# A change to a kernel

A Trainium2 kernel in raw Bass. Each change is traced through the code before it is run; then its result is given, and at the end why.

## The inputs

From the reference program:

~~~python
kernel_name = 'mk_conv_seq_d4_conv_nchw1024_f5b9f1'
~~~

The reference program's inputs, by name, type and shape:

~~~text
x: float32 [2, 1024, 64, 64]
L0_conv_w1: float32 [256, 1024, 1, 1]
L0_conv_g1: float32 [256]
L0_conv_b1: float32 [256]
L0_conv_m1: float32 [256]
L0_conv_v1: float32 [256]
L0_conv_w_off: float32 [18, 256, 3, 3]
L0_conv_b_off: float32 [18]
L0_conv_w2: float32 [256, 256, 3, 3]
L0_conv_g2: float32 [256]
L0_conv_b2: float32 [256]
L0_conv_m2: float32 [256]
L0_conv_v2: float32 [256]
L0_conv_w3: float32 [1024, 256, 1, 1]
L0_conv_g3: float32 [1024]
L0_conv_b3: float32 [1024]
L0_conv_m3: float32 [1024]
L0_conv_v3: float32 [1024]
L1_conv_w1: float32 [256, 1024, 1, 1]
L1_conv_w2: float32 [256, 256, 3, 3]
L1_conv_w3: float32 [1024, 256, 1, 1]
L1_conv_scale1: float32 [256]
L1_conv_bias1: float32 [256]
L1_conv_scale2: float32 [256]
L1_conv_bias2: float32 [256]
L1_conv_scale3: float32 [1024]
L1_conv_bias3: float32 [1024]
L2_conv_w1: float32 [256, 1024, 1, 1]
L2_conv_gn1_scale: float32 [256]
L2_conv_gn1_bias: float32 [256]
L2_conv_w_off: float32 [27, 256, 3, 3]
L2_conv_b_off: float32 [27]
L2_conv_w2: float32 [256, 256, 3, 3]
L2_conv_gn2_scale: float32 [256]
L2_conv_gn2_bias: float32 [256]
L2_conv_w3: float32 [1024, 256, 1, 1]
L2_conv_gn3_scale: float32 [1024]
L2_conv_gn3_bias: float32 [1024]
L3_conv_w_conv1: float32 [256, 1024]
L3_conv_bn1_s: float32 [256]
L3_conv_bn1_b: float32 [256]
L3_conv_wq: float32 [256, 256]
L3_conv_bnq_s: float32 [256]
L3_conv_bnq_b: float32 [256]
L3_conv_wk: float32 [256, 256]
L3_conv_bnk_s: float32 [256]
L3_conv_bnk_b: float32 [256]
L3_conv_wv: float32 [256, 256]
L3_conv_bnv_s: float32 [256]
L3_conv_bnv_b: float32 [256]
L3_conv_pos_h: float32 [256, 3, 1]
L3_conv_pos_w: float32 [256, 1, 3]
L3_conv_bnatt_s: float32 [256]
L3_conv_bnatt_b: float32 [256]
L3_conv_w_conv3: float32 [1024, 256]
L3_conv_bn3_s: float32 [1024]
L3_conv_bn3_b: float32 [1024]
~~~

## The kernel

This version passes the check below. Parts that the changes do not touch are left out, as marked.

~~~python
from contextlib import ExitStack, contextmanager
import numpy as np
import concourse.bass as bass
from concourse import mybir
ALU = mybir.AluOpType
ACT = mybir.ActivationFunctionType
AX = mybir.AxisListType
F32 = mybir.dt.float32
U32 = mybir.dt.uint32
ds = bass.ds
P = 128
NB = 2
CIN, CB = 1024, 256
KI, KB = CIN // P, CB // P
H = W = 64
FR = H + 2
PIX = H * W
TP = 512
RT = TP // W
NT = PIX // TP
SUB = TP // P
NSUB = NT * SUB
TAPS = 9
# ... lines 24 to 28 left out
UNITS = TAPS * SUB
RING = 6
# ... lines 31 to 43 left out
COLUMN, NPAR = {}, 0
# ... lines 45 to 47 left out
PRIMED = {
    "tensor": {"A_mm": 4, "B0_tr": 2, "B2_tr": 2, "C0_tr": 2, "C0_mm": 2, "C2_tr": 2, "C2_mm": 2,
               "D_c3": 8, "H_lg": 4, "H_br": 4},
    "scalar": {"A_ev": 4, "B0_tev": 2, "B2_tev": 2, "C0_ev": 2, "C2_ev": 2, "C0_h": 2, "C2_d": 2,
               "D_mid": 2, "D_ev": 2, "F_ev": 8, "G_mid": 2, "G_qev": 4, "H_mid": 2},
    "vector": {"B0_of": 2, "B2_of": 2, "C0_cmb": 40, "C2_cmb": 40, "C0_rs": 8, "C2_bs": 2,
               "D_rs": 8, "D_bs": 2, "F_bs": 8, "G_rs": 8, "G_vev": 2, "H_rs": 8, "H_pv": 4, "H_sub": 4},
# ... lines 55 to 60 stand in the diff
            return ctx.enter_context(nc.sbuf_tensor(name, shape, dt))
        sems = {}
        def sem(name):
            if name not in sems:
                sems[name] = ctx.enter_context(nc.semaphore(name))
            return sems[name]
        def settle(e):
            e.sem_inc(sem(f"settled_{e.engine.name}"), 1)
        @contextmanager
        def pairs(e, n=NT):
# ... lines 71 to 76 stand in the diff
        x1 = nc.dram_tensor("x1", (NB, CIN, PIX), F32, kind="Internal").ap()
        x2 = nc.dram_tensor("x2", (NB, CIN, PIX), F32, kind="Internal").ap()
        x3 = nc.dram_tensor("x3", (NB, CIN, PIX), F32, kind="Internal").ap()
# ... lines 80 to 83 left out
        def tile_of(a, b, t):
            return a[b].rearrange("(k p) n -> p k n", p=P)[:, :, ds(t * TP, TP)]
        hp = sb("hp", [P, KB, FR, FR])
        hq = sb("hq", [P, KB, FR, FR])
        w1s = sb("w1s", [P, KI, CB])
        w2s = sb("w2s", [P, TAPS, KB, CB])
# ... lines 90 to 92 left out
        X = [sb("X0", [P, KI, TP]), sb("X1", [P, KI, TP])]
        mid = sb("mid", [P, KB, TP])
# ... lines 95 to 132 left out
        samp = view(arena, RING * 1024, 2, SUB, CB)
        sampT = view(arena, RING * 1024 + 2048, 2, KB, TP)
# ... lines 135 to 143 left out
        ps = ctx.enter_context(nc.psum_tensor("ps", [P, 8, TP], F32))
        acc_ps = ps[:, 6:8, :].rearrange("p a (s c) -> p (a s) c", c=CB)
# ... lines 146 to 148 left out
        DER = {1: (0, KB), 2: (4, KB), 3: (8, KI)}
        def bn0(i, m):
            at, n = DER[i]
            return der[:, at + m:at + m + 1], der[:, at + n + m:at + n + m + 1]
        def inner(frame, c, t):
            return frame[:, c, ds(t * RT + 1, RT), 1:W + 1]
        def shifted(frame, c, t, tap):
            return frame[:, c, ds(t * RT + tap // 3, RT), tap % 3:tap % 3 + W]
        def rows(ap):
            return ap.rearrange("p (r w) -> p r w", w=W)
# ... lines 159 to 163 left out
        def sbias(key, m):
            s, b = SCALE_BIAS[key]
            return col(s, m), col(b, m)
        TAIL3 = {"C0": lambda m: bn0(3, m), "D": lambda m: sbias("L1_3", m),
# ... lines 168 to 170 left out
        COEF_STEPS = {"B0": 17, "B2": 20}
        def taps(ap):
            return ap.rearrange("p (k h) -> p k h", k=TAPS)
        def taps_last(ap):
            return ap.rearrange("p (k h) -> p h k", k=TAPS)
# ... lines 176 to 187 stand in the diff
            prime(sp, "sync")
            for dst, src in ((par[:, :], params), (ident[:, :], ident_d), (headstrip[:, :], headstrip_d),
# ... lines 190 to 192 left out
                sp.dma_start(dst, src).then_inc(sem("s_const"), 16)
# ... lines 194 to 198 left out
            def load_tiles(src, b, ld, freed):
                for u in range(2):
                    sp.dma_start(X[u][:, :, :], tile_of(src, b, u)).then_inc(sem(ld + str(u)), 16)
# ... lines 202 to 243 left out
                sp.wait_ge(sem("C0_c1"), b * (2 * NT) + 2 * NT)
# ... lines 245 to 280 left out
        def _(pool):
# ... lines 282 to 294 left out
                        pool.wait_ge(sem(name + "_tr"), b * NT + t0 + u + 1)
# ... lines 296 to 298 left out
            def gathers(name, bname, b):
# ... lines 300 to 302 left out
                with pairs(pool) as t0:
                    g0 = b * NT + t0
                    for u in range(2):
                        pool.wait_ge(sem(name + "_cmb"), g0 * UNITS + u * UNITS + 4)
# ... lines 307 to 309 left out
                        for n in range(UNITS):
                            k, s = divmod(n, SUB)
                            pool.wait_ge(sem(name + "_cmb"), g0 * UNITS + u * UNITS + n + 41 - RING)
                            settle(pool)
                            nc.gpsimd.indirect_dma_start(
                                out=ring[:, n % RING, :, :].rearrange("p a b -> p (a b)"), out_offset=None,
                                in_=tab_rows,
                                in_offset=bass.IndirectOffsetOnAxis(
                                    ap=idxw[:, u, s * TAPS + k:s * TAPS + k + 1], axis=1))\
# ... lines 319 to 337 stand in the diff
                gathers("C0", "B0", b)
                for i in (1, 2, 3):
                    if i == 2:
                        windows("B2", hq, b)
                        gathers("C2", "B2", b)
# ... lines 343 to 353 left out
        def _(pe):
# ... lines 355 to 364 left out
            def conv3(m, bank, src):
                for c in range(KB):
                    mm = pe.matmul(ps[:, bank, :], w3s[:, c, m * P:(m + 1) * P], src(c),
                                   start=(c == 0), stop=(c == KB - 1))
                return mm
            def phase_b(name, frame, n, b):
                def turn_offsets(g0, u):
# ... lines 372 to 374 left out
                    for s in range(SUB):
                        tr = pe.transpose(ps[:, 6 + u, s * 32:s * 32 + n],
                                          spare[0:n, u, s * P:(s + 1) * P], ident[0:n, 0:n])
                    tr.then_inc(sem(name + "_pe"), 1)
                with pairs(pe) as t0:
                    g0 = b * NT + t0
                    for u in range(2):
                        pe.wait_ge(sem(name + "_win"), g0 + u + 1)
                        pe.wait_ge(sem(name + "_tev"), g0 + u + 1)
                        for s in range(SUB):
                            for c in range(KB):
                                tr = pe.transpose(
                                    ps[:, 2 * u + s // 2, (s % 2) * CB + c * P:(s % 2) * CB + (c + 1) * P],
                                    win[:, u, c, s * P:(s + 1) * P], ident[:, :])
                        tr.then_inc(sem(name + "_tr"), 1)
                        if u == 1:
                            turn_offsets(g0, 0)
                        for k in range(TAPS):
                            for c in range(KB):
                                mm = pe.matmul(ps[0:n, 4 + u, :], woffs[:, k, c, 0:n],
                                               shifted(frame, c, t0 + u, k), start=(k == 0 and c == 0),
# ... lines 396 to 423 stand in the diff
                    if m >= 4 or banks_busy:
                        pe.wait_ge(sem(name + "_rs"), g0 * KI + u * KI + m + 5)
                    conv3(m, banks[m % 4], lambda c: mid[:, c, :]).then_inc(sem(name + "_c3"), 1)
            def next_conv1(name, g0, u, bank):
                conv1(X[u], bank, lambda k: pe.wait_ge(sem(name + "_xo"), g0 * KI + u * KI + k + 1))\
                    .then_inc(sem(name + "_c1"), 2)
# ... lines 430 to 437 left out
            def logits(g, u, j):
                k, c = divmod(j, KB)
                m = 2 * HG if k == TAPS - 1 else P
# ... lines 441 to 447 stand in the diff
            def turn_logits(g):
                pe.wait_ge(sem("H_lt"), g * 3 + 3)
                for s in range(SUB):
                    for i in range(3):
                        m = P if i < 2 else 2 * HG
                        tr = pe.transpose(ps[:, s, i * P:i * P + m], logit[i][0:m, s * P:(s + 1) * P],
                                          ident[0:m, 0:m])
                    tr.then_inc(sem("H_px"), 1)
            def first(g, t, u):
                for j in range(KB * TAPS):
                    logits(g, u, j)
                turn_logits(g)
            def step(g, t, u, more):
# ... lines 461 to 476 stand in the diff
                pe.wait_ge(sem("H_rs"), b * (NT * KI) + 8)
                with pairs(pe) as t0:
                    g0 = b * NT + t0
                    for u in range(2):
                        pe.wait_ge(sem(f"A_ld{u}"), g0 * 8 + 16)
                        pe.wait_ge(sem("A_ev"), g0 * 2 + 2 * u + 2)
                        conv1(X[u], 2 * u).then_inc(sem("A_mm"), 2)
                pe.wait_ge(sem("w_B0"), b * 16 + 16)
                pe.wait_ge(sem("A_ev"), b * (2 * NT) + 2 * NT + 4)
                phase_b("B0", hp, NOFF[0], b)
# ... lines 487 to 500 stand in the diff
                with pairs(pe) as t0:
                    g0 = b * NT + t0
                    for u in range(2):
                        pe.wait_ge(sem("D_mid"), g0 * 2 + u * 2 + 2)
                        for k in range(TAPS):
                            for c in range(KB):
                                for m in range(KB):
                                    mm = pe.matmul(ps[:, 4 + m, :], w2s[:, k, c, m * P:(m + 1) * P],
                                                   shifted(hp, c, t0 + u, k), start=(k == 0 and c == 0),
                                                   stop=(k == TAPS - 1 and c == KB - 1))
                        mm.then_inc(sem("D_mm"), 2)
                        tail("D", g0, u, g0 * 2 + u * 2 + 4, True)
                        pe.wait_ge(sem("D_ev"), g0 * 2 + u * 2 + 2)
                        pe.wait_ge(sem("D_bs"), g0 * 2 + u * 2 + 2)
                        next_conv1("D", g0, u, 6)
                norm(1, b)
                pe.wait_ge(sem("w_B2"), b * 16 + 16)
                phase_b("B2", hq, NOFF[2], b)
# ... lines 519 to 530 stand in the diff
                with pairs(pe) as t0:
                    g0 = b * NT + t0
                    for u in range(2):
                        for m in range(KI):
                            pe.wait_ge(sem("F_ev"), g0 * KI + u * KI + m + 1)
                            pe.wait_ge(sem("F_bs"), g0 * KI + u * KI + m + 1)
                            conv3(m, m, lambda c: inner(hp, c, t0 + u)).then_inc(sem("F_mm"), 1)
                pe.wait_ge(sem("F_ev"), b * (NT * KI) + NT * KI + 8)
# ... lines 539 to 562 left out
        def _(act):
# ... lines 564 to 566 left out
            def turn_b(name, b):
                with pairs(act) as t0:
                    g0 = b * NT + t0
                    for u in range(2):
                        act.wait_ge(sem(name + "_tr"), g0 + u + 3)
                        act.wait_ge(sem(name + "_ttf"), g0 + u + 1)
                        for i in range(2):
                            last = nc.scalar.activation(
# ... lines 575 to 613 stand in the diff
                    last = nc.scalar.activation(frame[:, c, 1:H + 1, 1:W + 1], frame[:, c, 1:H + 1, 1:W + 1],
# ... lines 615 to 626 stand in the diff
                    keep_logits(g, i)
                exps(g)
# ... lines 629 to 651 stand in the diff
                    for u in range(2):
                        act.wait_ge(sem("A_mm"), g0 * 2 + 2 * u + 6)
                        for m in range(KB):
                            s, t = bn0(1, m)
# ... lines 656 to 676 stand in the diff
                        act.wait_ge(sem("D_mm"), g0 * 2 + u * 2 + 2)
                        act.wait_ge(sem("D_c3"), g0 * KI + u * KI + 8)
                        for m in range(KB):
# ... lines 680 to 686 stand in the diff
                                .then_inc(sem("D_ev"), 1)
                act.wait_ge(sem("D_ev"), b * (2 * NT) + 2 * NT + 2)
                normalise(1, hq, b)
                turn_b("B2", b)
# ... lines 691 to 704 stand in the diff
                with pairs(act) as t0:
                    g0 = b * NT + t0
                    for u in range(2):
                        act.wait_ge(sem("F_xf"), g0 + u + 1)
                        for m in range(KI):
                            act.wait_ge(sem("F_mm"), g0 * KI + u * KI + m + 1)
                            nc.scalar.activation(X[u][:, m, :], ps[:, m, :], ACT.Copy)\
                                .then_inc(sem("F_ev"), 1)
                        act.wait_ge(sem("F_ev"), g0 * KI + u * KI + KI + 8)
                        act.dma_start(tile_of(yb, b, t0 + u), X[u][:, :, :]).then_inc(sem(f"F_st{u}"), 16)
                act.wait_ge(sem("N_st"), b * 3 + 3)
# ... lines 716 to 722 stand in the diff
                            nc.scalar.activation(mid[:, m, :], ps[:, m, :], ACT.Relu, bias=t, scale=s)\
                                .then_inc(sem("G_mid"), 1)
                        for j in range(2):
                            for m in range(KB):
                                act.wait_ge(sem("G_qk"), g0 * 6 + u * 6 + 2 * j + m + 1)
                                s, t = sbias(("bnq", "bnk")[j], m)
                                dst = inner(hp, m, t0 + u) if j else rows(qb[:, m, ds((t0 + u) * TP, TP)])
                                nc.scalar.activation(dst, rows(ps[:, 2 + 2 * j + m, :]), ACT.Relu,
                                                     bias=t, scale=s).then_inc(sem("G_qev"), 1)
# ... lines 732 to 734 left out
        def _(dve):
            prime(dve, "vector")
            nc.vector.memset(arena[:, 0:TABLE // (P * 17)], 0.0).then_inc(sem("s_zero"), 1)
            nc.vector.memset(hp[:, :, :, :], 0.0).then_inc(sem("s_pads"), 1)
# ... lines 739 to 797 left out
            def offsets(name, li, n, b):
                with pairs(dve) as t0:
                    g0 = b * NT + t0
                    for u in range(2):
                        dve.wait_ge(sem(name + "_cm"), g0 + u + 1)
                        nc.vector.tensor_scalar(spare[0:n, u, :], ps[0:n, 4 + u, :], boffs[0:n, li:li + 1],
                                                None, ALU.add).then_inc(sem(name + "_ot"), 1)
                        dve.wait_ge(sem(name + "_pe"), g0 + u + 1)
                        nc.vector.tensor_copy(
# ... lines 807 to 849 stand in the diff
                def link(ins):
# ... lines 851 to 854 left out
                for c in range(n):
                    last = nc.vector.bn_aggr(mv[:, c, :], stats[:, c, :, :].rearrange("p t s -> p (t s)"))
                last.then_inc(sem("N_mv"), 1)
# ... lines 858 to 868 left out
                link(nc.vector.tensor_tensor(gns[:, 0, 0:n], gnt[:, 2, 0:n], par[:, sc:sc + n], ALU.mult))
                link(nc.vector.tensor_tensor(gnt[:, 3, 0:n], ps[:, 0, 0:n], gns[:, 0, 0:n], ALU.mult))
# ... lines 871 to 915 stand in the diff
                    product(g, t, u, j)
                less_max(g)
                sums(g)
# ... lines 919 to 964 stand in the diff
                with pairs(dve) as t0:
                    g0 = b * NT + t0
                    for u in range(2):
# ... lines 968 to 973 left out
                        for m in range(KB):
                            dve.wait_ge(sem("G_qk"), g0 * 6 + u * 6 + 4 + m + 1)
                            s, t = sbias("bnv", m)
                            nc.vector.tensor_scalar(inner(hq, m, t0 + u), rows(ps[:, 6 + m, :]), s, t,
                                                    ALU.mult, ALU.add).then_inc(sem("G_vev"), 1)
# ... lines 979 to 1038 left out
~~~

## The check

Each version is built for the chip and then run in the instruction-level simulator with its race detector on. The run must end, and the outputs must be finite and agree with the reference within bounds. A version can fail by a data race, a semaphore race, a deadlock, NaN or inf, wrong values, a read of memory that it has not written, or a refusal by the build. The simulator fills memory that was never written with NaN and refuses most reads of bytes that still belong to an earlier tile. The race detector takes semaphore waits and drains, with what follows from them, as order. Queue order serves between TensorE's matmuls and transposes, except in the row-tile case below; on another engine it does not order a compute instruction's write after an earlier compute instruction's read, whatever the distance. It also counts as data races, when nothing orders them, two engines on one PSUM bank and 32-partition quadrant, reads included; two matmuls from different row tiles of one tiling mode into one bank and quadrant; and two Pool instructions in which different Q7 cores both read or both write the same 16 partitions, the cores being counted from each operand's start partition. A wait on an engine's compute instruction covers its earlier compute instructions. Most reads of SBUF or PSUM bytes last written under another tensor's name are refused, padding included.

## Change 1, to the kernel above

~~~diff
--- before.py
+++ after.py
@@ -55,6 +55,18 @@
     "gpsimd": {"H_ac": 2},
     "sync": {"B0_ttf": 2, "B2_ttf": 2, "F_xf": 2},
 }
+class Tile:
+    def __init__(self, base, off=0, per=1):
+        self.base, self.off, self.per = base, off, per
+    def __sub__(self, n):
+        return Tile(self.base, self.off - n)
+    def next(self):
+        return Tile(self.base, self.off + 1)
+    def __mul__(self, per):
+        return Tile(self.base, self.off, per)
+    def __add__(self, n):
+        at = self.base * self.per if self.per > 1 else self.base
+        return at + (self.off * self.per + n)
 def build(nc, x, w1, w2, w3, woff, boff, wqkv, params, pos, ident_d, headstrip_d, gmat_d, grid_d, out):
     with ExitStack() as ctx:
         def sb(name, shape, dt=F32):
@@ -71,6 +83,11 @@
             settle(e)
             with e.Fori(0, n // 2) as i:
                 yield i * 2
+        @contextmanager
+        def once(e, b):
+            settle(e)
+            with e.Fori(0, 1) as i:
+                yield b * NT + i
         def prime(e, engine):
             for name, n in PRIMED[engine].items():
                 e.sem_inc(sem(name), n)
@@ -176,12 +193,23 @@
         def heads(ap, s):
             return ap[:, s, :].rearrange("p (a h) -> p a h", a=1).broadcast_to([P, TAPS, HEADS])
         def attention(e, b, first, step):
-            first(b * NT, 0, 0)
+            with once(e, b) as g0:
+                first(Tile(g0), 0, 0)
             with pairs(e, NT - 2) as t0:
                 for u in range(2):
-                    step(b * NT + t0 + u, t0 + u, u, True)
-            step(b * NT + (NT - 2), NT - 2, 0, True)
-            step(b * NT + (NT - 1), NT - 1, 1, False)
+                    step(Tile(b * NT + t0 + u), t0 + u, u, True)
+            for u in range(2):
+                with once(e, b) as g0:
+                    step(Tile(g0, NT - 2 + u), NT - 2 + u, u, u == 0)
+        def deformable(e, b, step, drain):
+            for t in range(2):
+                with once(e, b) as g0:
+                    step(Tile(g0, t), t, t, t)
+            with pairs(e, NT - 2) as t0:
+                for u in range(2):
+                    step(Tile(b * NT + t0 + (2 + u)), t0 + (2 + u), u, 2)
+            with once(e, b) as g0:
+                drain(Tile(g0, NT), NT, 0)
         block = ctx.enter_context(nc.Block())
         @block.sync
         def _(sp):
@@ -319,19 +347,19 @@
                                 .then_inc(sem(name + f"_g{n % RING}"), 16)
             def first(g, t, u):
                 for s in range(SUB):
-                    pool.wait_ge(sem("H_rc"), g * 4 + s + 1)
+                    pool.wait_ge(sem("H_rc"), g * 4 + (s + 1))
                     nc.gpsimd.tensor_tensor(taps(lg[:, s, :]), taps(lg[:, s, :]), heads(rmx, s), ALU.mult)\
                         .then_inc(sem("H_at"), 1)
             def step(g, t, u, more):
                 for k in range(1, TAPS):
                     for c in range(KB):
                         i = (k - 1) * KB + c
-                        pool.wait_ge(sem("H_pv"), g * 18 + k * KB + c + 1 + 4)
-                        pool.wait_ge(sem("H_ac"), g * 16 + i + 1)
+                        pool.wait_ge(sem("H_pv"), g * 18 + (k * KB + c + 1 + 4))
+                        pool.wait_ge(sem("H_ac"), g * 16 + (i + 1))
                         nc.gpsimd.tensor_tensor(acc_v[:, c, :], acc_v[:, c, :],
                                                 vprod[:, i % 4, :], ALU.add).then_inc(sem("H_ac"), 1)
                 if more:
-                    first(g + 1, t + 1, 1 - u)
+                    first(g.next(), t + 1, 1 - u)
             with pool.Fori(0, NB) as b:
                 pool.wait_ge(sem("A_ev"), b * (2 * NT) + 2 * NT + 4)
                 windows("B0", hp, b)
@@ -396,28 +424,68 @@
                                                stop=(k == TAPS - 1 and c == KB - 1))
                         mm.then_inc(sem(name + "_cm"), 1)
                     turn_offsets(g0, 1)
-            def deform(name, g0, u):
+            def deform(name, g, u, single, prev, before0, after):
                 def turn(k):
                     K = u * TAPS + k
-                    pe.wait_ge(sem(name + "_cmb"), g0 * UNITS + u * UNITS + 4 * k + 4 + 40)
-                    pe.wait_ge(sem(name + "_ev"), g0 * TAPS + K + 1)
+                    pe.wait_ge(sem(name + "_cmb"), g * UNITS + (4 * k + 4 + 40))
+                    pe.wait_ge(sem(name + "_ev"), g * TAPS + (k + (2 if single else 1)))
                     for c in range(KB):
                         for s in range(SUB):
-                            tr = pe.transpose(ps[:, 2 * (K % 2) + c, s * P:(s + 1) * P],
+                            tr = pe.transpose(ps[:, (0 if single else 2 * (K % 2)) + c, s * P:(s + 1) * P],
                                               samp[:, K % 2, s, c * P:(c + 1) * P], ident[:, :])
                     tr.then_inc(sem(name + "_tr"), 1)
-                turn(0)
                 for k in range(TAPS):
-                    if k + 1 < TAPS:
-                        turn(k + 1)
-                    K = u * TAPS + k
-                    pe.wait_ge(sem(name + "_ev"), g0 * TAPS + K + 3)
-                    for c in range(KB):
-                        for m in range(KB):
-                            mm = pe.matmul(ps[:, 4 + m, :], w2s[:, k, c, m * P:(m + 1) * P],
-                                           sampT[:, K % 2, c, :], start=(k == 0 and c == 0),
-                                           stop=(k == TAPS - 1 and c == KB - 1))
-                    mm.then_inc(sem(name + "_mm"), 1)
+                    turn(k)
+                    if k == 0:
+                        if prev:
+                            conv2(name, g - 1, 1 - u, TAPS - 1)
+                        continue
+                    if k == 1:
+                        before0()
+                    conv2(name, g, u, k - 1)
+                    after(k - 1)
+            def conv2(name, g, u, k):
+                pe.wait_ge(sem(name + "_ev"), g * TAPS + (k + 3))
+                for c in range(KB):
+                    for m in range(KB):
+                        mm = pe.matmul(ps[:, 4 + m, :], w2s[:, k, c, m * P:(m + 1) * P],
+                                       sampT[:, (u * TAPS + k) % 2, c, :], start=(k == 0 and c == 0),
+                                       stop=(k == TAPS - 1 and c == KB - 1))
+                mm.then_inc(sem(name + "_mm"), 1)
+            def tail0(g, u, k):
+                if k == 0:
+                    pe.wait_ge(sem("C0_mid"), g * 2 + 2)
+                    pe.wait_ge(sem("C0_h"), g * 2 + 2)
+                for m in (2 * k, 2 * k + 1):
+                    if m < KI:
+                        if m >= 2:
+                            pe.wait_ge(sem("C0_rs"), g * KI + (m - 1 + 8))
+                        conv3(m, 2 + m % 2, lambda c: mid[:, c, :]).then_inc(sem("C0_c3"), 1)
+                    elif m < 2 * KI:
+                        j = m - KI
+                        if j == 0:
+                            pe.wait_ge(sem("C0_rs"), g * KI + (KI + 8))
+                        pe.wait_ge(sem("C0_xo"), g * KI + (j + 1))
+                        for i in range(KB):
+                            mm = pe.matmul(ps[:, 2 + i, :], w1s[:, j, i * P:(i + 1) * P], X[u][:, j, :],
+                                           start=(j == 0), stop=(j == KI - 1))
+                        if j == KI - 1:
+                            mm.then_inc(sem("C0_c1"), 2)
+            def step0(g, t, u, prev):
+                deform("C0", g, u, True, prev,
+                       lambda: pe.wait_ge(sem("C0_mid"), g * 2 + 0) if prev else None,
+                       lambda k: tail0(g - 1, 1 - u, k) if prev else None)
+            def drain0(g, t, u):
+                conv2("C0", g - 1, 1, TAPS - 1)
+                for k in range(KI):
+                    tail0(g - 1, 1, k)
+            def step2(g, t, u, prev):
+                def before0():
+                    pe.wait_ge(sem("C2_d"), g * 2 + 2)
+                    pe.wait_ge(sem("C2_bs"), g * 2 + 2)
+                deform("C2", g, u, False, prev, before0, lambda k: None)
+            def drain2(g, t, u):
+                conv2("C2", g - 1, 1, TAPS - 1)
             def tail(name, g0, u, mid_count, banks_busy, banks=(0, 1, 2, 3)):
                 pe.wait_ge(sem(name + "_mid"), mid_count)
                 for m in range(KI):
@@ -441,7 +509,7 @@
                 at = P - HG - (k % 4) * 2 * HG - c * HG
                 if j == 0:
                     pe.wait_ge(sem("H_sub"), g * 4 + 4)
-                pe.wait_ge(sem("H_pd"), g * 18 + j + 1)
+                pe.wait_ge(sem("H_pd"), g * 18 + (j + 1))
                 pe.matmul(ps[0:m, k // 4, :], headstrip[:, at:at + m], kprod[:, (u * 18 + j) % 4, :],
                           start=(k % 4 == 0 and c == 0), stop=(c == KB - 1 and (k % 4 == 3 or k == TAPS - 1)))\
                     .then_inc(sem("H_lg"), 1)
@@ -461,16 +529,16 @@
                 pe.wait_ge(sem("H_rs"), g * KI + 8)
                 for j in range(KB * TAPS):
                     if more:
-                        logits(g + 1, 1 - u, j)
+                        logits(g.next(), 1 - u, j)
                     J = u * 18 + j
-                    pe.wait_ge(sem("H_wd"), g * 18 + j + 1)
-                    pe.wait_ge(sem("H_pv"), g * 18 + j + 1)
+                    pe.wait_ge(sem("H_wd"), g * 18 + (j + 1))
+                    pe.wait_ge(sem("H_pv"), g * 18 + (j + 1))
                     for s in range(SUB):
                         tr = pe.transpose(ps[:, 4 + J % 4, s * P:(s + 1) * P],
                                           wide[:, J % 4, s, :], ident[:, :])
                     tr.then_inc(sem("H_br"), 1)
                 if more:
-                    turn_logits(g + 1)
+                    turn_logits(g.next())
                 tail("H", g, 0, g * 2 + 4, False, (4, 5, 6, 7))
             with pe.Fori(0, NB) as b:
                 pe.wait_ge(sem("w_A"), b * 16 + 16)
@@ -487,14 +555,7 @@
                 pe.wait_ge(sem("w_C0"), b * 48 + 48)
                 pe.wait_ge(sem("B0_tev"), b * NT + NT + 2)
                 pe.wait_ge(sem("B0_of"), b * NT + NT + 2)
-                with pairs(pe) as t0:
-                    g0 = b * NT + t0
-                    for u in range(2):
-                        pe.wait_ge(sem("C0_rs"), g0 * KI + u * KI + 8)
-                        pe.wait_ge(sem("C0_h"), g0 * 2 + u * 2 + 2)
-                        deform("C0", g0, u)
-                        tail("C0", g0, u, g0 * 2 + u * 2 + 2, False)
-                        next_conv1("C0", g0, u, 4)
+                deformable(pe, b, step0, drain0)
                 pe.wait_ge(sem("w_D"), b * 48 + 48)
                 pe.wait_ge(sem("C0_h"), b * (2 * NT) + 2 * NT + 2)
                 pe.wait_ge(sem("C0_rs"), b * (NT * KI) + NT * KI + 8)
@@ -519,12 +580,7 @@
                 pe.wait_ge(sem("w_C2"), b * 16 + 16)
                 pe.wait_ge(sem("B2_tev"), b * NT + NT + 2)
                 pe.wait_ge(sem("B2_of"), b * NT + NT + 2)
-                with pairs(pe) as t0:
-                    g0 = b * NT + t0
-                    for u in range(2):
-                        pe.wait_ge(sem("C2_d"), g0 * 2 + u * 2 + 2)
-                        pe.wait_ge(sem("C2_bs"), g0 * 2 + u * 2 + 2)
-                        deform("C2", g0, u)
+                deformable(pe, b, step2, drain2)
                 norm(2, b)
                 pe.wait_ge(sem("w_F"), b * 16 + 16)
                 pe.wait_ge(sem("N2_ok"), b + 1)
@@ -575,39 +631,76 @@
                                 tt[:, u, 2 * i:2 * i + 2, :].rearrange("p s c -> p (s c)"),
                                 ps[:, 2 * u + i, :], ACT.Copy)
                         last.then_inc(sem(name + "_tev"), 1)
-            def deform(name, g0, u):
-                def turned(k):
-                    K = u * TAPS + k
-                    act.wait_ge(sem(name + "_tr"), g0 * TAPS + K + 3)
-                    act.wait_ge(sem(name + "_mm"), g0 * TAPS + K + 1)
-                    for c in range(KB):
-                        last = nc.scalar.activation(sampT[:, K % 2, c, :], ps[:, 2 * (K % 2) + c, :], ACT.Copy)
-                    last.then_inc(sem(name + "_ev"), 1)
-                act.wait_ge(sem(name + "_cst"), g0 + u + 1)
+            def turned(name, g, u, k):
+                K = u * TAPS + k
+                act.wait_ge(sem(name + "_tr"), g * TAPS + (k + 3))
+                act.wait_ge(sem(name + "_mm"), g * TAPS + (k + 1))
+                for c in range(KB):
+                    bank = c + (0 if name == "C0" else 2 * (K % 2))
+                    last = nc.scalar.activation(sampT[:, K % 2, c, :], ps[:, bank, :], ACT.Copy)
+                last.then_inc(sem(name + "_ev"), 1)
+            def deform(name, g, u, prev, after):
+                act.wait_ge(sem(name + "_cst"), g * 1 + 1)
                 for k in range(TAPS):
                     for s in range(SUB):
                         n = k * SUB + s
-                        N = u * UNITS + n
-                        act.wait_ge(sem(name + f"_g{n % RING}"),
-                                    g0 * (UNITS // RING * 16) + (N // RING) * 16 + 16)
+                        act.wait_ge(sem(name + f"_g{n % RING}"), g * (UNITS // RING * 16) + ((n // RING) * 16 + 16))
                         if n % 2 == 0:
-                            act.wait_ge(sem(name + "_cmb"), g0 * UNITS + N + 38)
+                            act.wait_ge(sem(name + "_cmb"), g * UNITS + (n + 38))
                         nc.scalar.activation(acc_ps[:, n % 4, :], ring[:, n % RING, 0, :], ACT.Copy,
                                              scale=coefw[:, u, 0, s * TAPS + k:s * TAPS + k + 1])\
                             .then_inc(sem(name + "_mul"), 1)
                     if k:
-                        turned(k - 1)
-                turned(TAPS - 1)
-            def finish(name, g0, u, dst, b, t, buf=None):
-                X_ = X[u if buf is None else buf]
-                for m in range(KI):
-                    act.wait_ge(sem(name + "_rs"), g0 * KI + u * KI + m + 9)
+                        turned(name, g, u, k - 1)
+                    elif prev:
+                        turned(name, g - 1, 1 - u, TAPS - 1)
+                    after(k)
+            def finish(name, g, u, dst, b, t, ms=range(KI)):
+                for m in ms:
+                    act.wait_ge(sem(name + "_rs"), g * KI + (m + 9))
                     bias = TAIL3[name](m)[1] if name != "G" else gns[:, 1, m:m + 1]
-                    nc.scalar.activation(X_[:, m, :], X_[:, m, :], ACT.Relu, bias=bias)\
+                    nc.scalar.activation(X[u][:, m, :], X[u][:, m, :], ACT.Relu, bias=bias)\
                         .then_inc(sem(name + "_xo"), 1)
-                act.wait_ge(sem(name + "_xo"), g0 * KI + u * KI + KI)
-                act.dma_start(tile_of(dst, b, t), X_[:, :, :])\
-                    .then_inc(sem(name + f"_xst{u if buf is None else buf}"), 16)
+                if ms[-1] == KI - 1:
+                    act.wait_ge(sem(name + "_xo"), g * KI + KI)
+                    act.dma_start(tile_of(dst, b, t), X[u][:, :, :]).then_inc(sem(name + f"_xst{u}"), 16)
+            def mid0(g):
+                act.wait_ge(sem("C0_mm"), g * TAPS + (TAPS + 2))
+                for m in range(KB):
+                    s, t = bn0(2, m)
+                    nc.scalar.activation(mid[:, m, :], ps[:, 4 + m, :], ACT.Relu, bias=t, scale=s)\
+                        .then_inc(sem("C0_mid"), 1)
+            def h1(g, t):
+                act.wait_ge(sem("C0_c1"), g * 2 + 2)
+                for m in range(KB):
+                    s, t_ = sbias("L1_1", m)
+                    nc.scalar.activation(inner(hp, m, t), rows(ps[:, 2 + m, :]), ACT.Relu,
+                                         bias=t_, scale=s).then_inc(sem("C0_h"), 1)
+            def step0(g, t, u, prev, b):
+                def after(k):
+                    if k == 0 and prev == 2:
+                        h1(g - 2, t - 2)
+                    if k == 1 and prev:
+                        mid0(g - 1)
+                    if 3 <= k < 7 and prev:
+                        finish("C0", g - 1, 1 - u, x1, b, t - 1, range(2 * k - 6, 2 * k - 4))
+                deform("C0", g, u, prev, after)
+            def drain0(g, t, u, b):
+                turned("C0", g - 1, 1, TAPS - 1)
+                h1(g - 2, t - 2)
+                mid0(g - 1)
+                finish("C0", g - 1, 1, x1, b, t - 1)
+                h1(g - 1, t - 1)
+            def conv2_out(g, t):
+                act.wait_ge(sem("C2_mm"), g * TAPS + (TAPS + 2))
+                for m in range(KB):
+                    nc.scalar.activation(inner(hp, m, t), rows(ps[:, 4 + m, :]), ACT.Copy)\
+                        .then_inc(sem("C2_d"), 1)
+            def step2(g, t, u, prev):
+                deform("C2", g, u, prev, lambda k: conv2_out(g - 1, t - 1) if k == 1 and prev else None)
+            def drain2(g, t, u):
+                turned("C2", g - 1, 1, TAPS - 1)
+                conv2_out(g - 1, t - 1)
             def normalise(i, frame, b):
                 act.wait_ge(sem("N_st"), b * 3 + i)
                 for c in range(KB):
@@ -615,12 +708,12 @@
                                                 ACT.Relu, bias=gns[:, 1, c:c + 1], scale=gns[:, 0, c:c + 1])
                 last.then_inc(sem(f"N{i}_ok"), 1)
             def keep_logits(g, i):
-                act.wait_ge(sem("H_lg"), g * 18 + min(8 * i + 8, 18) + 4)
+                act.wait_ge(sem("H_lg"), g * 18 + (min(8 * i + 8, 18) + 4))
                 m = P if i < 2 else 2 * HG
                 nc.scalar.activation(logit[i], ps[0:m, i, :], ACT.Copy).then_inc(sem("H_lt"), 1)
             def exps(g):
                 for s in range(SUB):
-                    act.wait_ge(sem("H_sub"), g * 4 + s + 1 + 4)
+                    act.wait_ge(sem("H_sub"), g * 4 + (s + 1 + 4))
                     nc.scalar.activation(lg[:, s, :], lg[:, s, :], ACT.Exp).then_inc(sem("H_ex"), 1)
             def first(g, t, u, b):
                 for i in range(3):
@@ -629,23 +722,23 @@
             def step(g, t, u, more, b):
                 act.wait_ge(sem("H_at"), g * 4 + 4)
                 for j in range(KB * TAPS):
-                    act.wait_ge(sem("H_br"), g * 18 + j + 1)
+                    act.wait_ge(sem("H_br"), g * 18 + (j + 1))
                     nc.scalar.activation(
                         wide[:, (u * 18 + j) % 4, :, :].rearrange("p s (h d) -> p s h d", d=HD),
                         lg[:, :, j * HG:(j + 1) * HG].rearrange("p s (h a) -> p s h a", a=1)
                         .broadcast_to([P, SUB, HG, HD]), ACT.Copy).then_inc(sem("H_wd"), 1)
                     if more and j % 8 == 1 and j > 8:
-                        keep_logits(g + 1, j // 8 - 1)
+                        keep_logits(g.next(), j // 8 - 1)
                 if more:
-                    keep_logits(g + 1, 2)
+                    keep_logits(g.next(), 2)
                 for c in range(KB):
-                    act.wait_ge(sem("H_ac"), g * 16 + 14 + c + 1 + 2)
+                    act.wait_ge(sem("H_ac"), g * 16 + (14 + c + 1 + 2))
                     s, t_ = sbias("bnatt", c)
                     nc.scalar.activation(mid[:, c, :], acc_v[:, c, :], ACT.Relu, bias=t_, scale=s)\
                         .then_inc(sem("H_mid"), 1)
                 if more:
-                    exps(g + 1)
-                finish("H", g, 0, out, b, t, u)
+                    exps(g.next())
+                finish("H", g, u, out, b, t)
             with act.Fori(0, NB) as b:
                 with pairs(act) as t0:
                     g0 = b * NT + t0
@@ -656,21 +749,8 @@
                             nc.scalar.activation(inner(hp, m, t0 + u), rows(ps[:, 2 * u + m, :]), ACT.Relu,
                                                  bias=t, scale=s).then_inc(sem("A_ev"), 1)
                 turn_b("B0", b)
-                with pairs(act) as t0:
-                    g0 = b * NT + t0
-                    for u in range(2):
-                        deform("C0", g0, u)
-                        act.wait_ge(sem("C0_mm"), g0 * TAPS + u * TAPS + TAPS + 2)
-                        for m in range(KB):
-                            s, t = bn0(2, m)
-                            nc.scalar.activation(mid[:, m, :], ps[:, 4 + m, :], ACT.Relu,
-                                                 bias=t, scale=s).then_inc(sem("C0_mid"), 1)
-                        finish("C0", g0, u, x1, b, t0 + u)
-                        act.wait_ge(sem("C0_c1"), g0 * 2 + u * 2 + 2)
-                        for m in range(KB):
-                            s, t = sbias("L1_1", m)
-                            nc.scalar.activation(inner(hp, m, t0 + u), rows(ps[:, 4 + m, :]), ACT.Relu,
-                                                 bias=t, scale=s).then_inc(sem("C0_h"), 1)
+                deformable(act, b, lambda g, t, u, prev: step0(g, t, u, prev, b),
+                           lambda g, t, u: drain0(g, t, u, b))
                 with pairs(act) as t0:
                     g0 = b * NT + t0
                     for u in range(2):
@@ -680,7 +760,7 @@
                             s, t = sbias("L1_2", m)
                             nc.scalar.activation(mid[:, m, :], ps[:, 4 + m, :], ACT.Relu,
                                                  bias=t, scale=s).then_inc(sem("D_mid"), 1)
-                        finish("D", g0, u, x2, b, t0 + u)
+                        finish("D", Tile(g0, u), u, x2, b, t0 + u)
                         act.wait_ge(sem("D_c1"), g0 * 2 + u * 2 + 2)
                         for m in range(KB):
                             nc.scalar.activation(inner(hq, m, t0 + u), rows(ps[:, 6 + m, :]), ACT.Copy)\
@@ -691,14 +771,7 @@
                 act.wait_ge(sem("B2_of"), b * NT + NT + 2)
                 nc.scalar.activation(tmp[:, 8, :].rearrange("p (t k) -> p t k", k=TAPS), offs[:, :, 18:27],
                                      ACT.Exp, scale=-1.0).then_inc(sem("B2_ex"), 1)
-                with pairs(act) as t0:
-                    g0 = b * NT + t0
-                    for u in range(2):
-                        deform("C2", g0, u)
-                        act.wait_ge(sem("C2_mm"), g0 * TAPS + u * TAPS + TAPS + 2)
-                        for m in range(KB):
-                            nc.scalar.activation(inner(hp, m, t0 + u), rows(ps[:, 4 + m, :]), ACT.Copy)\
-                                .then_inc(sem("C2_d"), 1)
+                deformable(act, b, step2, drain2)
                 act.wait_ge(sem("C2_d"), b * (2 * NT) + 2 * NT + 2)
                 normalise(2, hp, b)
                 act.wait_ge(sem("s_spend"), b * 4 + 2)
@@ -716,7 +789,7 @@
                 with pairs(act) as t0:
                     g0 = b * NT + t0
                     for u in range(2):
-                        finish("G", g0, u, x3, b, t0 + u)
+                        finish("G", Tile(g0, u), u, x3, b, t0 + u)
                         act.wait_ge(sem("G_c1"), g0 * 2 + u * 2 + 2)
                         for m in range(KB):
                             s, t = sbias("bn1", m)
@@ -807,43 +880,47 @@
                             offs[:, ds((t0 + u) * SUB, SUB), 0:n],
                             ps[:, 6 + u, 0:SUB * 32].rearrange("p (s n) -> p s n", n=32)[:, :, 0:n])\
                             .then_inc(sem(name + "_of"), 1)
-            def deform(name, bname, g0, t, u):
+            def deform(name, g, t, u, after):
                 nc.vector.tensor_copy(coefw[:, u, :, :], coef[:, :, ds(t * UNITS, UNITS)])\
                     .then_inc(sem(name + "_cst"), 1)
-                dve.wait_ge(sem(name + "_cst"), g0 + u + 1)
+                dve.wait_ge(sem(name + "_cst"), g * 1 + 1)
                 for n0 in range(0, UNITS, 2):
                     k = n0 // SUB
-                    K = u * TAPS + k
                     for j in (1, 2, 3):
                         for n in (n0, n0 + 1):
                             s = n % SUB
-                            N = u * UNITS + n
                             if j == 1 and n == n0:
-                                dve.wait_ge(sem(name + "_mul"), g0 * UNITS + N + 2)
-                            elif j == 1:
-                                pass
-                            else:
-                                dve.wait_ge(sem(name + "_ch2"),
-                                            g0 * (2 * UNITS) + (u * UNITS + n0) * 2 + 2 * (j - 2) + (n - n0) + 1)
+                                dve.wait_ge(sem(name + "_mul"), g * UNITS + (n + 2))
+                            elif j > 1:
+                                dve.wait_ge(sem(name + "_ch2"), g * (2 * UNITS) + (n0 * 2 + 2 * (j - 2) + (n - n0) + 1))
                             if j == 3 and n % SUB == 0:
-                                dve.wait_ge(sem(name + "_tr"), g0 * TAPS + K + 1)
-                            dst = acc_ps[:, n % 4, :] if j < 3 else samp[:, K % 2, s, :]
+                                dve.wait_ge(sem(name + "_tr"), g * TAPS + (k + 1))
+                            dst = acc_ps[:, n % 4, :] if j < 3 else samp[:, (u * TAPS + k) % 2, s, :]
                             nc.vector.scalar_tensor_tensor(
                                 dst, ring[:, n % RING, j, :],
                                 coefw[:, u, j, s * TAPS + k:s * TAPS + k + 1], acc_ps[:, n % 4, :],
                                 ALU.mult, ALU.add)\
                                 .then_inc(sem(name + ("_ch2" if j < 3 else "_cmb")), 1)
-            def residual(name, g0, u, ms=range(KI), buf=None):
-                X_, bank = (X[u], 0) if buf is None else (X[buf], 4)
-                if ms[0] == 0 and buf is None:
-                    dve.wait_ge(sem(name + f"_ld{u}"), g0 * 8 + 16)
-                elif ms[0] == 0:
-                    dve.wait_ge(sem(name + f"_ld{buf}"), (g0 - buf) * 8 + 16)
+                    if n0 % SUB:
+                        after(k)
+            def residual(name, g, u, banks, ms=range(KI)):
+                if ms[0] == 0:
+                    dve.wait_ge(sem(name + f"_ld{u}"), (g - u) * 8 + 16)
                 for m in ms:
-                    dve.wait_ge(sem(name + "_c3"), g0 * KI + u * KI + m + 1 + (8 if name == "D" else 0))
-                    nc.vector.scalar_tensor_tensor(X_[:, m, :], ps[:, bank + m % 4, :], TAIL3[name](m)[0],
-                                                   X_[:, m, :], ALU.mult, ALU.add)\
+                    dve.wait_ge(sem(name + "_c3"), g * KI + (m + 1 + (8 if name == "D" else 0)))
+                    nc.vector.scalar_tensor_tensor(X[u][:, m, :], ps[:, banks[m % len(banks)], :],
+                                                   TAIL3[name](m)[0], X[u][:, m, :], ALU.mult, ALU.add)\
                         .then_inc(sem(name + "_rs"), 1)
+            def step0(g, t, u, prev):
+                deform("C0", g, t, u, lambda k: residual("C0", g - 1, 1 - u, (2, 3), range(2 * k - 4, 2 * k - 2))
+                       if prev and 2 <= k < 6 else None)
+            def drain0(g, t, u):
+                residual("C0", g - 1, 1, (2, 3))
+            def step2(g, t, u, prev):
+                deform("C2", g, t, u, lambda k: tile_stats("C2_d", 4, "C2", g - 1, t - 1, KB)
+                       if prev and k == 1 else None)
+            def drain2(g, t, u):
+                tile_stats("C2_d", 4, "C2", g - 1, t - 1, KB)
             def norm(i, b):
                 n, _, params_of = GN[i]
                 count = [0]
@@ -871,45 +948,45 @@
                 nc.vector.tensor_tensor(gns[:, 1, 0:n], par[:, bi:bi + n], gnt[:, 3, 0:n], ALU.subtract)\
                     .then_inc(sem("N_st"), 1)
                 assert count[0] == GN_STEPS
-            def tile_stats(read, banks, name, g0, t, u, n):
+            def tile_stats(read, banks, name, g, t, n):
                 for m in range(n):
-                    dve.wait_ge(sem(read), (g0 + u) * n + m + 1 + PRIMED["scalar"][read])
+                    dve.wait_ge(sem(read), g * n + (m + 1 + PRIMED["scalar"][read]))
                     nc.vector.bn_stats(stats[:, m, ds(t, 1), :].rearrange("p a s -> p (a s)"),
                                        ps[:, banks + m, :]).then_inc(sem(name + "_bs"), 1)
             def product(g, t, u, j):
                 k, c = divmod(j, KB)
-                dve.wait_ge(sem("H_lg"), g * 18 + j + 1)
+                dve.wait_ge(sem("H_lg"), g * 18 + (j + 1))
                 nc.vector.scalar_tensor_tensor(
                     rows(kprod[:, (u * 18 + j) % 4, :]), shifted(hp, c, t, k), posk[:, c, k:k + 1],
                     rows(qb[:, c, ds(t * TP, TP)]), ALU.add, ALU.mult).then_inc(sem("H_pd"), 1)
             def weigh(g, t, u, j):
                 k, c = divmod(j, KB)
-                dve.wait_ge(sem("H_br"), g * 18 + j + 1 + 4)
+                dve.wait_ge(sem("H_br"), g * 18 + (j + 1 + 4))
                 if k == 0:
-                    dve.wait_ge(sem("H_mid"), g * 2 + c + 1)
+                    dve.wait_ge(sem("H_mid"), g * 2 + (c + 1))
                     dst = acc_v[:, c, :]
                 else:
                     i = (k - 1) * KB + c
-                    dve.wait_ge(sem("H_ac"), g * 16 + max(i - 3, 0) + 2)
+                    dve.wait_ge(sem("H_ac"), g * 16 + (max(i - 3, 0) + 2))
                     dst = vprod[:, i % 4, :]
                 nc.vector.tensor_tensor(rows(dst), rows(ps[:, 4 + (u * 18 + j) % 4, :]),
                                         shifted(hq, c, t, k), ALU.mult).then_inc(sem("H_pv"), 1)
             def less_max(g):
                 for s in range(SUB):
-                    dve.wait_ge(sem("H_px"), g * 4 + s + 1)
+                    dve.wait_ge(sem("H_px"), g * 4 + (s + 1))
                     nc.vector.tensor_reduce(mx[:, s, :], taps_last(ps[:, s, 0:TAPS * HEADS]), AX.X, ALU.max)\
                         .then_inc(sem("H_ch"), 1)
                 for s in range(SUB):
-                    dve.wait_ge(sem("H_ch"), g * 8 + s + 1)
+                    dve.wait_ge(sem("H_ch"), g * 8 + (s + 1))
                     nc.vector.tensor_tensor(taps(lg[:, s, :]), taps(ps[:, s, 0:TAPS * HEADS]),
                                             heads(mx, s), ALU.subtract).then_inc(sem("H_sub"), 1)
             def sums(g):
                 for s in range(SUB):
-                    dve.wait_ge(sem("H_ex"), g * 4 + s + 1)
+                    dve.wait_ge(sem("H_ex"), g * 4 + (s + 1))
                     nc.vector.tensor_reduce(smx[:, s, :], taps_last(lg[:, s, :]), AX.X, ALU.add)\
                         .then_inc(sem("H_ch"), 1)
                 for s in range(SUB):
-                    dve.wait_ge(sem("H_ch"), g * 8 + 4 + s + 1)
+                    dve.wait_ge(sem("H_ch"), g * 8 + (4 + s + 1))
                     nc.vector.reciprocal(rmx[:, s, :], smx[:, s, :]).then_inc(sem("H_rc"), 1)
             def first(g, t, u):
                 for j in range(KB * TAPS):
@@ -919,46 +996,35 @@
             def step(g, t, u, more):
                 for j in range(KB * TAPS + 1):
                     if more and j < KB * TAPS:
-                        product(g + 1, t + 1, 1 - u, j)
+                        product(g.next(), t + 1, 1 - u, j)
                     if j:
                         weigh(g, t, u, j - 1)
                 if more:
-                    less_max(g + 1)
-                residual("H", g, 0, range(0, 4), u)
+                    less_max(g.next())
+                residual("H", g, u, (4, 5, 6, 7), range(0, 4))
                 if more:
-                    sums(g + 1)
-                residual("H", g, 0, range(4, KI), u)
+                    sums(g.next())
+                residual("H", g, u, (4, 5, 6, 7), range(4, KI))
             with dve.Fori(0, NB) as b:
                 offsets("B0", 0, NOFF[0], b)
                 coefficients("B0", NOFF[0], b)
+                deformable(dve, b, step0, drain0)
                 with pairs(dve) as t0:
                     g0 = b * NT + t0
                     for u in range(2):
-                        deform("C0", "B0", g0, t0 + u, u)
-                        residual("C0", g0, u)
-                with pairs(dve) as t0:
-                    g0 = b * NT + t0
-                    for u in range(2):
-                        residual("D", g0, u)
-                        tile_stats("D_ev", 6, "D",
-                                   g0, t0 + u, u, KB)
+                        residual("D", Tile(g0, u), u, (0, 1, 2, 3))
+                        tile_stats("D_ev", 6, "D", Tile(g0, u), t0 + u, KB)
                 dve.wait_ge(sem("D_bs"), b * (2 * NT) + 2 * NT + 2)
                 norm(1, b)
                 offsets("B2", 1, NOFF[2], b)
                 coefficients("B2", NOFF[2], b)
-                with pairs(dve) as t0:
-                    g0 = b * NT + t0
-                    for u in range(2):
-                        deform("C2", "B2", g0, t0 + u, u)
-                        tile_stats("C2_d", 4,
-                                   "C2", g0, t0 + u, u, KB)
+                deformable(dve, b, step2, drain2)
                 dve.wait_ge(sem("C2_bs"), b * (2 * NT) + 2 * NT + 2)
                 norm(2, b)
                 with pairs(dve) as t0:
                     g0 = b * NT + t0
                     for u in range(2):
-                        tile_stats("F_ev", 0,
-                                   "F", g0, t0 + u, u, KI)
+                        tile_stats("F_ev", 0, "F", Tile(g0, u), t0 + u, KI)
                 dve.wait_ge(sem("F_bs"), b * (KI * NT) + KI * NT + 8)
                 norm(3, b)
                 dve.wait_ge(sem("N_st"), b * 3 + 3)
~~~

### Trace

1. The hunks, in order.
 - `Tile` is added: base plus a constant offset. `+` returns a plain expression.
 - `once` is added: a one-trip `Fori` after `settle`.
 - `attention` now passes `Tile`s, and `deformable` is added: tiles 0 and 1 singly, then pairs, then a drain.
 - Pool: constants in the H counts are bracketed, and `g + 1` becomes `g.next()`.
 - PE: `deform` is rewritten, and `conv2`, `tail0`, `step0/2`, `drain0/2` are new. C0 transposes go to banks 0-1, conv3 and conv1 to 2-3, conv2 stays in 4-5.
 - PE loops for C0 and C2 are replaced by `deformable`.
 - ACT: `turned`, `deform`, `finish`, `mid0`, `h1`, `conv2_out`, with work of tile g-1 spread over the taps of tile g.
 - DVE: `deform`, `residual(…, banks, ms)`, `tile_stats`, with residuals inside the taps.

2. `Tile` arithmetic. `g * UNITS + (n + 2)` gives base·36 + off·36 + n + 2. With `g * 1 + 1`, `per` is 1 and the base is used plainly. `__sub__` and `next` drop `per`, yet they are always applied before the multiplication. `g * 2 + 0` for Tile(g0,1) gives 2·g0 + 2. `(g - u) * 8 + 16`: in the pair loop at u=0, g-1 has index t0+1 and buffer 1, so the value is 8·t0+16, the old pair value. At u=1, index t0+2 and buffer 0 give 8(t0+2)+16. Both match. `tail("H", g, 0, …)` computes `g0 * KI + u * KI`, which becomes plain at the first `+`. Good.

3. Callers of the changed signatures. `residual` now needs `banks`; C0, D and H pass them. Does a G call remain unchanged in the left-out DVE lines 968-973? Those lines cannot be read. `residual` uses `TAIL3[name]` and PSUM from a `_c3` count, whereas `finish` treats "G" apart with `gns`; the G step on DVE thus looks written inline. Nothing printed shows a stale call. `finish` for D, G and H and `tile_stats` for D and F are all updated.

4. C0 transposes on single banks. `turn(k)` waits `C0_ev >= 9g + k + 2`. `C0_ev` is primed 2, so the real count is 9g+k: every earlier tap is evacuated, including tap 8 of g-1 at k=0. ACT reads `bank = c + 0`, the same banks 0 and 1. `turned(k)` waits `_tr >= 9g+k+3` (primed 2: this tap done) and `_mm >= 9g+k+1` (primed 2: conv2 of the tap two back done), so `sampT[K%2]` is free. Nine taps per tile with `u*TAPS` keeps parity alternating across tiles. This closes.

5. conv2 in banks 4-5. For tile g, `conv2(g-1, 8)` follows `turn(0)`, then `turn(1)`, `before0`, `conv2(g, 0)`. `before0` waits `C0_mid >= 2g`; `C0_mid` is not primed and gains two per tile, so `mid0(g-1)` has read both banks. `mid0` waits `C0_mm >= 9(g-1)+11`, real 9g, which is the last tap of g-1. With prev=0 no wait is made: at b=1 the earlier use ended in the previous batch, with D and the later phases between. Phase B's use of bank 4+u is closed by the retained `B0_of` wait.
 `mid` itself: is its old content still being read by conv3 of g-2? Those matmuls precede conv2(g-1,8) on PE, and the `C0_mm` wait covers earlier PE instructions. Closed.

6. Banks 2-3. conv3 m waits for m>=2 `C0_rs >= 8g + m + 7`; primed 8, real 8g+m-1, hence residual m-2 of the same bank is done. `residual` reads `banks[m % 2]` of (2,3), matching `2 + m % 2`. m=0 and 1 wait `C0_h >= 2g+2`, primed 2, real 2g: h1 of the preceding tile has read both banks. conv1 starts after `8g + 16`, real 8(g+1), so all eight residuals are finished. It writes both banks and increments `C0_c1` by 2 at j=7; `h1` waits `2g+2`. The open accumulation over several taps shares no bank with transposes (0-1) or conv2 (4-5), so no other `start` clears its bits; the Trainium skill (PSUM) limits that clearing to one bank and the quadrants written.

7. Can the new interleaving deadlock? Middle tile g:
 - PE: turn0, conv2(g-1,8), turn1, conv2(g,0), conv3 0-1; turn2, conv2(g,1), conv3 2-3; turn3, 4-5; turn4, 6-7; turn5, conv1 0-1; turn6, 2-3; turn7, 4-5; turn8, 6-7.
 - ACT: muls tap 0, turned(g-1,8), h1(g-2); muls 1, turned(0), mid0(g-1); taps 3 to 6 end with `finish` of rows 0-1, 2-3, 4-5, 6-7.
 - DVE: taps 2 to 5 end with residuals 0-1, 2-3, 4-5, 6-7.
 h1(g-2) needs conv1 of g-2, which PE ends in step g-1 after turn8; that needs ev 7, given by ACT at tap 8 of step g-1. mid0(g-1) needs conv2(g-1,8), after turn0, needing only DVE's tap 0. DVE after tap 2 needs conv3 0-1, after turn1 and mid0; the ev(0) that turn1 waits for and mid0 are both made by ACT at tap 1. Residual 2-3 needs turn2, whose ev(1) ACT gives at tap 2. Residual 4-5 needs turn3 and ev(2), given at ACT tap 3 before its `finish`. Residual 6-7 needs ev(3), ACT tap 4, behind `finish` 0-1, whose residuals DVE made after tap 2. ACT's finish at tap 6 needs residuals made after DVE tap 5. conv1 0-1 needs xo from ACT tap 3. All edges point backwards.

8. First and last trips. t=0: prev 0, no tail. t=1: prev 1, tail of tile 0, no h1. t=2: h1(0). t=7: h1(5). Drain: ACT turned(7,8), h1(6), mid0(7), finish(7), h1(7); PE conv2(7,8) then tail0(7,k=0..7); DVE residual(7). PE's tail0 needs h(6), issued before mid0. Every count totals as before (`C0_h` 16, `C0_rs` 64 per batch), so PE's D waits and the sync wait on `C0_c1` are still met.

9. X buffers. Tile g-1 uses `X[1-u]`; conv1, finish and store all name that buffer. The load's free condition is left out, but its semaphores `C0_c1` and `C0_xst` keep their counts. A load of tile g-1 needs g-3's conv1, finished in step g-2, and g-3's store, issued in step g-2, so there is no cycle on such a condition.

10. C2. Two bank pairs remain; `turn` waits ev real 9g+k-1, two taps back. `conv2_out(g-1)` at ACT tap 1 waits mm tap 8; `tile_stats` on DVE after tap 1 waits `C2_d` per m, so bank 4+m is read by DVE only after ACT's read. PE's `before0` waits `C2_d` and `C2_bs` at 2g+2, both primed 2, before overwriting. PE turn0 and turn1 precede that wait, so DVE's tap 1 is not held. No cycle.

11. Gather and accumulator counts. 36/6 gathers per slot keeps `g*96 + (n//6)*16 + 16` equal to the old value. acc slots: ACT at even n waits real 36g+n-2, so the earlier pair in that bank is combined. DVE waits both muls of the pair before reading the bank. `coefw[:,u]` is rewritten only after `_mul` and `_tr` waits of tile g-1, which cover tile g-2's readers on ACT and DVE.

12. Attention loops become one-trip loops with the same tile numbers 0, 6 and 7 and the same buffers. Bracketing only changes constant grouping. `t - 1` and `t - 2` on loop values resemble the former `g0 - buf`, so the form is not new.

13. Weighing: no fault was found. The riskiest new access is conv3 and conv1 reusing banks 2-3 beside DVE residuals and ACT h1; it is closed by `pe.wait_ge(sem("C0_rs"), g * KI + (m - 1 + 8))` and the `C0_h` wait. What remains is the unseen G lines and load conditions. The forecast is a pass.

Verdict before the run: it passes the check (chance of passing: 85 in 100).

### Result

The version passed the check.

## Why change 1 passed

A near version failed with a data race:

~~~text
PsumBankConflict: PSUM bank conflict (core 0): PE WRITE(ps) and the earlier DVE READ(ps) both use PSUM bank 2, partitions 0-31, and nothing orders them: the earlier instruction is DVE instruction #247 and engine PE is only synchronized with DVE instructions through #246.
[cut]
~~~

From that version to this one:

~~~diff
--- before.py
+++ after.py
@@ -198,17 +198,17 @@
             with pairs(e, NT - 2) as t0:
                 for u in range(2):
-                    step(Tile(b * NT + t0, u), t0 + u, u, True)
-            with once(e, b) as g0:
-                step(Tile(g0, NT - 2), NT - 2, 0, True)
-                step(Tile(g0, NT - 1), NT - 1, 1, False)
+                    step(Tile(b * NT + t0 + u), t0 + u, u, True)
+            for u in range(2):
+                with once(e, b) as g0:
+                    step(Tile(g0, NT - 2 + u), NT - 2 + u, u, u == 0)
         def deformable(e, b, step, drain):
-            with once(e, b) as first:
-                step(Tile(first), 0, 0, 0)
-                step(Tile(first, 1), 1, 1, 1)
+            for t in range(2):
+                with once(e, b) as g0:
+                    step(Tile(g0, t), t, t, t)
             with pairs(e, NT - 2) as t0:
                 for u in range(2):
-                    step(Tile(b * NT + t0, 2 + u), t0 + (2 + u), u, 2)
-            with once(e, b) as first:
-                drain(Tile(first, NT), NT, 0)
+                    step(Tile(b * NT + t0 + (2 + u)), t0 + (2 + u), u, 2)
+            with once(e, b) as g0:
+                drain(Tile(g0, NT), NT, 0)
         block = ctx.enter_context(nc.Block())
         @block.sync
@@ -464,4 +464,6 @@
                     elif m < 2 * KI:
                         j = m - KI
+                        if j == 0:
+                            pe.wait_ge(sem("C0_rs"), g * KI + (KI + 8))
                         pe.wait_ge(sem("C0_xo"), g * KI + (j + 1))
                         for i in range(KB):
~~~

The riskiest place is PE reusing banks 2 and 3 for conv1 straight after conv3, while DVE still reads the conv3 results there. `conv3(m, 2 + m % 2, ...)` puts rows 6 and 7 in banks 2 and 3, and `residual` reads them there. The wait before row 7, `C0_rs` at `g * KI + (m - 1 + 8)`, asks 8g+14. With 8 primed that is six residuals, rows 0 to 5. `C0_xo` at j=0 covers only row 0.

The line that holds is `pe.wait_ge(sem("C0_rs"), g * KI + (KI + 8))`: 8g+16, all eight residuals done before the first conv1 matmul.

The near version lacks it and was refused: PE write against DVE read on bank 2, #247 unsynchronized, PE synchronized through #246. The pair is likely conv1 j=0, i=0 against residual row 6. In a tile step, `turn(5)` waits for tap 5's last combine, which DVE issues just before that residual, so the numbers fit. Row 7 in bank 3 was equally open.

The rule is in the task's check (two engines on one bank and quadrant) and in the Trainium skill's PSUM page, which calls it a hardware error. The kernel before the change ran this conv1 in banks 4 and 5, away from conv3's banks 0 to 3.

The trace in hindsight. The forecast was right. Step 6 decided it: it counted row m-2 done before conv3 m, and "conv1 starts after `8g + 16`, real 8(g+1)", the exact line the near version lacks. Step 13 instead named the m-1+8 wait and `C0_h` as the closing lines; that wait alone leaves rows 6 and 7 open.

Step 7 has one false phrase: turn0 "needing only DVE's tap 0". `turn(0)` also waits `C0_ev` at 9g+2, real 9g, which `turned` of tap 8 supplies. Its list also omits conv1's wait on residual 7; DVE issues that after tap 5, and the last PE work it needs is conv3 of row 7, which PE issues after turn4 and ahead of conv1's wait, so no cycle arises.

Steps 3 and 9 rested on left-out G and load lines; the pass settles them for the simulator.

To carry over. When a tail is moved onto fewer PSUM banks, count for each first write whether the semaphore wait covers the last reader of that bank; here the wait inside the conv3 loop stopped two rows short of conv1.
